# A change to a kernel

A Trainium2 kernel in raw Bass. Each change is traced through the code before it is run; then its result is given, and at the end why.

## The inputs

From the reference program:

~~~python
kernel_name = 'mk_pixart_seq_d2_seqx_r8_73e909'
~~~

The reference program's inputs, by name, type and shape:

~~~text
x: float32 [2, 512, 128]
ctx_1024: float32 [2, 77, 128]
cond_1024: float32 [2, 128]
L0_xcond_ln1_g: float32 [128]
L0_xcond_ln1_b: float32 [128]
L0_xcond_aff1_w: float32 [128, 256]
L0_xcond_aff1_b: float32 [256]
L0_xcond_ln2_g: float32 [128]
L0_xcond_ln2_b: float32 [128]
L0_xcond_aff2_w: float32 [128, 256]
L0_xcond_aff2_b: float32 [256]
L0_xcond_sa_qw: float32 [128, 128]
L0_xcond_sa_qb: float32 [128]
L0_xcond_sa_kw: float32 [128, 128]
L0_xcond_sa_kb: float32 [128]
L0_xcond_sa_vw: float32 [128, 128]
L0_xcond_sa_vb: float32 [128]
L0_xcond_sa_ow: float32 [128, 128]
L0_xcond_sa_ob: float32 [128]
L0_xcond_ca_qw: float32 [128, 128]
L0_xcond_ca_qb: float32 [128]
L0_xcond_ca_kw: float32 [128, 128]
L0_xcond_ca_kb: float32 [128]
L0_xcond_ca_vw: float32 [128, 128]
L0_xcond_ca_vb: float32 [128]
L0_xcond_ca_ow: float32 [128, 128]
L0_xcond_ca_ob: float32 [128]
L0_xcond_ffn_w1: float32 [128, 512]
L0_xcond_ffn_b1: float32 [512]
L0_xcond_ffn_w2: float32 [512, 128]
L0_xcond_ffn_b2: float32 [128]
L1_xcond_ln_gamma: float32 [128]
L1_xcond_ln_beta: float32 [128]
L1_xcond_Wq: float32 [128, 128]
L1_xcond_Wk: float32 [128, 128]
L1_xcond_Wv: float32 [128, 128]
L1_xcond_router_W: float32 [384, 3]
L1_xcond_router_b: float32 [3]
L1_xcond_e_w1: float32 [3, 384, 256]
L1_xcond_e_b1: float32 [3, 256]
L1_xcond_e_w2: float32 [3, 256, 128]
L1_xcond_e_b2: float32 [3, 128]
L1_xcond_gate_w1: float32 [384, 128]
L1_xcond_gate_b1: float32 [128]
L1_xcond_gate_w2: float32 [128, 128]
L1_xcond_gate_b2: float32 [128]
L1_xcond_out_w: float32 [128, 128]
L1_xcond_out_b: float32 [128]
~~~

## The kernel

This version passes the check below. Parts that the changes do not touch are left out, as marked.

~~~python
from contextlib import ExitStack
import concourse.bass as bass
from concourse import mybir
F32 = mybir.dt.float32
BF16 = mybir.dt.bfloat16
ALU = mybir.AluOpType
ACT = mybir.ActivationFunctionType
AX = mybir.AxisListType
B, L, D = 2, 512, 128
H, DH = 16, 8
LC = 77
DFF = 512
P = 128
QT = L // P
E, RH = 3, 256
RC = RH // P
NE = E * RC + 1
NF = DFF // P
EPS = 1e-5
SCALE = 1.0 / (DH ** 0.5)
SCALE1 = D ** -0.5
HEADS = 4
GROUPS = H // HEADS
PARTS = 3
Q_RUNS = [(0, 0, 3), (3, 1, 2), (5, 2, 1)]
K_RUNS = [(5, None, 1), (3, None, 2), (0, None, 3)]
STACK_DMAS = 16 * 3
STRIP_DMAS = 16 * 2
STACK = 6 * DH
STRIP = 64
VECTORS = [("ln1_g", 1), ("ln1_b", 1), ("aff1_b", 2), ("ln2_g", 1), ("ln2_b", 1), ("aff2_b", 2),
# ... lines 32 to 35 left out
EARLY = [("vec", sum(n for _, n in VECTORS)), ("aff1_w", 2 * D), ("sa_qw", D), ("sa_kw", D),
         ("sa_vw", D)]
LATE = [("ctxT", B * LC), ("ca_kw", D), ("ca_vw", D), ("Wk", D), ("WqT", D), ("Wv", D),
# ... lines 39 to 41 left out
def places(fields):
    at, out = 0, {}
    for name, n in fields:
        out[name] = at
        at += n
    return out, at
VEC_AT, _ = places(VECTORS)
EARLY_AT, EARLY_N = places(EARLY)
LATE_AT, LATE_N = places(LATE)
SELF, CROSS = 0, 1
TWO_ONES = 1 + 0x3F80 / 2 ** 23
EVENTS = (4 * QT, 4)
OPENING = 2
LEAD = 8
BLOCKS = [(kind, k) for k in range(H // 4) for kind in ("q", "k")]
BUILT = H // 4
FIRST = 4
K_SLOTS = (0, 1, 2, 0, 1, 0)
Q_SLOTS = (0, 0, 0, 1, 1, 2)
ROUND = (0, 1, "M", "M", 2, "V", 3, "M", "M")
WITH_V = ROUND.index("V")
RING = GROUPS
HIDDEN_RING = (3, 6)
CHUNKS = (NE - 1,) + tuple(range(NE - 1))
def plan():
    steps = []
# ... lines 68 to 72 left out
    def maxima(last_unit):
        if todo and units.index(todo[0][0]) < last_unit:
            u, e = todo.pop(0)
            steps.append(("maxima", u, e))
            if e == EVENTS[u[0]] - 1:
                steps.append(("split",) + u)
    def put(n, place, step):
        due.setdefault((n, place), []).append(step)
# ... lines 81 to 102 left out
    for n, step in ((3, "small_ln"), (4, "small_hidden"), (7, "small_router")):
# ... lines 104 to 107 left out
    for n, (unit, kt) in enumerate(rounds):
        kind, b, g = unit
        at = units.index(unit)
        last = kt == (QT if kind == SELF else 1) - 1
# ... lines 112 to 116 left out
            def group_maxima():
                for _ in range(EVENTS[CROSS]):
                    maxima(len(units))
# ... lines 120 to 147 left out
        if last and g % 2 == 1:
# ... lines 149 to 152 left out
            if r == 1:
# ... lines 154 to 156 left out
                if kind == SELF:
# ... lines 158 to 160 left out
                    if b == 0:
                        put(n + 7, len(ROUND) - 1, ("strips_q",))
        for place, token in enumerate(ROUND):
            for step in due.pop((n, place), []):
                if step[0] == "reach":
                    reach = step[1]
                else:
                    steps.append(step)
            if token == "M":
                maxima(reach)
            elif token == "V" and n and unit != (CROSS, 1, 0):
                steps.append(("values",) + rounds[n - 1] + (n - 1,))
            elif token == "V":
                pass
            else:
                steps.append(("scores", unit, kt, n, token))
                steps.append(("exps", unit, kt, n, token))
    steps += [("values",) + rounds[-1] + (len(rounds) - 1,), ("gather", CROSS, 1, 1)]
    steps += [("context", 0), ("natural", CROSS, 1, 1), ("hidden_x", 0, 0), ("normalise", CROSS, 1, 1)]
    steps += [("turn", CROSS, 1), ("hidden_x", 0, 1), ("context_probs", 0), ("project", CROSS, 1), ("residual", CROSS, 1)]
    steps += [("context_value", 0), ("norm", 0, 1), ("moments", 0, 1)]
    steps += [("hidden_ev", 0, 0), ("router", 0), ("hidden_ev", 0, 1)]
    steps += hidden(0, 2, 3)
    steps += [("centre", 0, 1), ("norm_back", 0, 1), ("router_probs", 0)]
    steps += hidden(0, 3, 4) + [("gate", 0)]
    steps += [("ffn1", 1, c) for c in range(NF)]
    steps += hidden(0, 4, 5) + [("expert", 0, 0)]
    steps += [("ffn2", 1, c) for c in range(NF)]
    steps += hidden(0, 5, 6) + [("tanh", 0), ("norm", 1, 1), ("moments", 1, 1)] + hidden(0, 6, 7)
    steps += [("expert", 0, 1), ("centre", 1, 1), ("expert", 0, 2), ("norm_back", 1, 1), ("context", 1), ("out", 0)]
    steps += [("hidden_x", 1, c) for c in range(3)] + [("context_probs", 1)]
    steps += [("hidden_x", 1, 3), ("context_value", 1), ("hidden_x", 1, 4), ("hidden_x", 1, 5)]
    steps += [("hidden_ev", 1, 0), ("router", 1), ("hidden_ev", 1, 1), ("hidden_ev", 1, 2), ("router_probs", 1)]
    steps += [("gate", 1), ("hidden_ev", 1, 3), ("expert", 1, 0), ("hidden_ev", 1, 4), ("tanh", 1), ("hidden_x", 1, 6)]
    steps += [("hidden_ev", 1, 5), ("expert", 1, 1), ("hidden_ev", 1, 6), ("expert", 1, 2), ("out", 1)]
    return steps
def hidden(b, first, end):
    return [(half, b, c) for c in range(first, end) for half in ("hidden_x", "hidden_ev")]
def counts(steps):
    seen, out = {}, []
    for s in steps:
        k = s[0]
        out.append(seen.get(k, 0))
        seen[k] = out[-1] + 1
    return out
def block_program(nc, x_nat, x_T, early, late, router_b, rows, out):
    steps = plan()
    nth = counts(steps)
    TURNS = {"mrows": "mT_out", "natural": "o_out", "turn": "oT_out", "project": "x_out",
             "queries": "rest_qx", "ctx_k": "kxf_out", "ctx_v": "v1_out", "small_ln": "ln_copied",
             "small_hidden": "hidden_copied", "small_router": "router_copied", "fold": "fold_out"}
    bank_reader, before = [], ("v_out", 2)
    for st, n in zip(steps, nth):
        bank_reader.append(before)
        if st == ("queries", 0):
            before = ("qxf_out", 1)
        elif st[0] in TURNS:
            before = (TURNS[st[0]], 1 if st[0] == "queries" else n + 1)
    event_at, ev = {}, 0
    for s in steps:
        if s[0] == "maxima":
            event_at[s[1:]] = ev
            ev += 1
        elif s[0] == "xblock" and s[1] % 2:
            event_at[s] = ev
            ev += 1
    norm_nth = {s[1:]: nth[i] for i, s in enumerate(steps) if s[0] == "norm"}
    residual_nth = {s[1:]: nth[i] for i, s in enumerate(steps) if s[0] == "residual"}
    ROUNDS = sum(s[0] == "scores" for s in steps) // HEADS
    CROSS_1 = ROUNDS - GROUPS
    split_nth = {s[1:]: nth[i] for i, s in enumerate(steps) if s[0] == "split"}
    mrows_nth = {s[1:]: nth[i] for i, s in enumerate(steps) if s[0] == "mrows"}
    queries_nth = {s[1]: nth[i] for i, s in enumerate(steps) if s[0] == "queries"}
    with ExitStack() as ctx:
        def sb(name, shape, dt=F32):
            return ctx.enter_context(nc.sbuf_tensor(name, shape, dt))
        def psum(name, shape, dt=F32):
            return ctx.enter_context(nc.psum_tensor(name, shape, dt))
        def sem(name):
            return ctx.enter_context(nc.semaphore(name))
        xn = sb("xn", [P, B * QT, D])
        xT = sb("xT", [P, B, L])
        w_early = sb("w_early", [P, EARLY_N])
# ... lines 244 to 259 left out
        QS = sb("QS", [P, B, H // 2, L], BF16)
        KS = sb("KS", [P, B, H // 2, L], BF16)
        QX = sb("QX", [P, B, H // 2, L], BF16)
        KX = sb("KX", [P, H // 2, B * LC], BF16)
# ... lines 264 to 273 left out
        VS = sb("VS", [P, B * QT, H, 32])
        VX = sb("VX", [LC, B, H, 32])
        PT = sb("PT", [P, 2, HEADS, L])
        negm = sb("negm", [P, RING, QT, 2, 2])
        mrest = sb("mrest", [P, RING, QT, 2, 2])
        mpart = sb("mpart", [P, RING, QT, 2, PARTS, 2], BF16)
        mT = sb("mT", [PARTS * HEADS, 2, L], BF16)
        U = sb("U", [P, 2, L])
        rden = sb("rden", [P, 2, QT, 8])
        O = sb("O", [P, QT, D])
        OT = sb("OT", [P, L])
        csa = sb("csa", [P, 2])
        kT1 = sb("kT1", [P, B * LC])
        kfold = sb("kfold", [P, B * LC])
        v1 = sb("v1", [LC, B, D])
        hbias = sb("hbias", [P, E * RC + 1, B])
        rbias = sb("rbias", [P, B, E])
        hT = VS[:, :, :, :].rearrange("p (b a) h c -> p b (a h c)", b=B).rearrange("p b (f t) -> p b f t", t=L)
        s1 = sb("s1", [P, B, QT, LC])
        mx1 = sb("mx1", [P, B, QT])
        sum1 = sb("sum1", [P, B, QT])
        rec1 = sb("rec1", [P, B, QT])
        p1T = sb("p1T", [LC, B, L])
        evT = sb("evT", [P, B, L])
        lg = sb("lg", [P, B, QT, E])
        rmx = sb("rmx", [P, B, QT])
        rsum = sb("rsum", [P, B, QT])
        rrec = sb("rrec", [P, B, QT])
        ehf = [w[:, :, :, :].rearrange("p b k t -> p (b k t)").bitcast(F32) for w in (QS, KS)]
        acc = PT[:, 0, 0:2, :]
        gT = PT[:, 0, 2:4, :]
        y = PT[:, 1, 0:2, :]
        S = psum("S", [P, 3, 512])
        ST = psum("ST", [P, 3, 512])
        UP = psum("UP", [P, 512])
        MB = psum("MB", [P, 512])
        MB16 = MB[:, :].bitcast(BF16)
        def bank(b, i):
            n = 4 * b + i
            if n < 4:
                return ST[:, n, :] if n < 3 else S[:, 2, :]
            return [S[:, 0, :], S[:, 1, :], UP[:, :], MB[:, :]][n - 4]
        def block_bank(n):
            if n < FIRST:
                return [ST[:, 2, :], S[:, 2, :], ST[:, 0, :], MB[:, :]][n]
            return [ST[:, 1, :], ST[:, 2, :], ST[:, 0, :]][(n - FIRST) % 3]
        def mlp_bank(b, c):
            return S[:, c % 2, :] if b == 0 else bank(b, c)
        def mlp_out_bank(b):
            return S[:, 0, :] if b == 0 else bank(b, 3)
        def eh(b, c):
            return ehf[b][:, c * L:(c + 1) * L]
        def norm_bank(site, b, i):
            return S[:, i, :] if (site, b) == (1, 0) else bank(b, i)
        def hidden_bank(b, c):
            if b == 0:
                return bank(0, c % HIDDEN_RING[0])
            return [bank(1, 0), bank(1, 1), bank(0, 2), bank(0, 3), bank(0, 0), bank(0, 1)][c % HIDDEN_RING[1]]
        def expert_bank(b, e):
            return [bank(0, 3), bank(0, 1), bank(0, 2)][e] if b == 0 else [bank(1, 3), bank(1, 1), bank(0, 2)][e]
        def gate_bank(b):
            return bank(0, 3) if b == 0 else bank(1, 2)
        scr_q = nc.dram_tensor("scr_q", [B + 1, 6, P, L], BF16, kind="Internal").ap()
        scr_k = nc.dram_tensor("scr_k", [B, 6, P, L], BF16, kind="Internal").ap()
        scr_kx = nc.dram_tensor("scr_kx", [6, P, B * LC], BF16, kind="Internal").ap()
        def ve(name, i=0, n=1):
            at = EARLY_AT["vec"] + VEC_AT[name] + i
            return w_early[:, at:at + n]
        def we(name, i=0, n=D):
            at = EARLY_AT[name] + i * D
            return w_early[:, at:at + n]
        def wl(name, i=0, n=D):
            at = LATE_AT[name] + i * D
            return w_late[:, at:at + n]
        names = """ld_x0 ld_x1 ld_early ld_qkv ld_xT ld_late ld_small ident16_set ident_set consts ones_set vs_set late_set zeros_set
            selq_zero selk_zero selq_set selk_set kones_set
            aff_ready aff_out stats_out rstd_in rstd_out bn_out normed_out normT_ready xnT_out0 xnT_out1
            q_ready k_ready v_ready q1_out k1_out v_out q2_out k2_out rest_q rest_k q3_out k3_out
            block_ready block_act block_dve qf_ready qf_out split1
            stack_q0 stack_k0 strips_0 stack_q1 stack_k1 stack_qx0 stack_kx strips_1_0 strips_1_1 strips_qx0_0 strips_qx0_1 xblock_ready xblock_act
            ctx_ready ctx_v_ready kxf_out split_x strips_kx vx_out kT1_out v1_out
            ln_ready hidden_ready router_ready ln_copied hidden_copied router_copied
            mod_step mod2_step mod2_out small_out
            s_ready max_out mp1 mp2 mparts mrows_ready mT_out mrows_in0 mrows_in1
            st_ready exp_out u_ready u_out nat_ready rden_out o_out turn_ready oT_out
            proj_ready x_out qx_ready qx1_out qxf_out split_qx rest_qx qx2_out qx3_out
            n_ready n_stats n_aggr n_var n_rstd n_normed nT_ready nT_out0 nT_out1
            f_ready f_out f2_ready x3_out l_s_ready l_max l_sub l_exp l_sum l_rec l_p l_pT l_pT_out
            l_ev l_ev_out r_ready r_lg r_mx r_sub r_exp r_sum r_rec r_p
            fold_ready fold_out x3_nat a0_step a0_out
            e_ready e_out gate_ready gate_sum gate_out expert_ready acc_step acc_out t_out y_out
            stored""".split()
        s = {n: sem(n) for n in names}
        block = ctx.enter_context(nc.Block())
        def stack(eng, scr, dense, runs, done, parts):
            for at, first, times in runs:
                name, n = parts[times - 1 if first is None else first]
                eng.wait_ge(s[name], n)
                if first is None:
                    src = dense[:, 0:times, :]
                else:
                    src = dense[:, first:first + 1, :].to_broadcast([P, times, dense.shape[2]])
                eng.dma_start(scr[at:at + times].rearrange("i p t -> p i t"), src).then_inc(done, 16)
        def strips(eng, dst, scr, done, k0=0, k1=H // 2):
            for q in range(2):
                src = scr[:, 64 * q:64 * q + 64, :].rearrange("i (d k) t -> i d k t", d=DH)
                eng.dma_start(dst[STRIP * q:STRIP * q + STACK, k0:k1, :].rearrange("p k t -> p (k t)"),
                              src[:, :, k0:k1, :].rearrange("i d k t -> i d (k t)")).then_inc(done, 16)
        @block.sync
        def _(sp):
            sp.dma_start(xn[:, 0:QT, :], x_nat[:, 0:QT, :]).then_inc(s["ld_x0"], 16)
            sp.dma_start(w_early[:, 0:EARLY_AT["sa_qw"]], early[:, 0:EARLY_AT["sa_qw"]]).then_inc(s["ld_early"], 16)
            sp.dma_start(w_early[:, EARLY_AT["sa_qw"]:], early[:, EARLY_AT["sa_qw"]:]).then_inc(s["ld_qkv"], 16)
            sp.dma_start(xn[:, QT:B * QT, :], x_nat[:, QT:B * QT, :]).then_inc(s["ld_x1"], 16)
            sp.dma_start(w_late[:, :], late).then_inc(s["ld_late"], 16)
            sp.dma_start(xT[:, :, :], x_T).then_inc(s["ld_xT"], 16)
            sp.dma_start(rb_row[:, :], router_b).then_inc(s["ld_small"], 16)
            sp.dma_start(wide_rows[:, :, :], rows).then_inc(s["ld_small"], 16)
            for i, step in enumerate(steps):
                if step[0] == "mrows":
                    kind, b, g = step[1:]
                    n = nth[i]
                    sp.wait_ge(s["mT_out"], n + 1)
                    dst = QS if kind == SELF else QX
                    for q in range(2):
                        row = STRIP * q + STACK
                        sp.dma_start(dst[row:row + PARTS, b, 2 * g:2 * g + 2, :],
                                     mT[2 * PARTS * q:2 * PARTS * (q + 1), n % 2, :]
                                     ).then_inc(s[f"mrows_in{n % 2}"], 16)
                elif step[0] == "stack1":
                    stack(sp, scr_q[1], part1[:, 0, :, :], Q_RUNS, s["stack_q1"], [("split1", x) for x in (1, 3, 4)])
                    stack(sp, scr_k[1], part1[:, 1, :, :], K_RUNS, s["stack_k1"], [("split1", x) for x in (5, 7, 8)])
                elif step[0] == "strips1":
                    k = step[1] * GROUPS
                    sp.wait_ge(s["stack_q1"], STACK_DMAS)
                    strips(sp, QS[:, 1, :, :], scr_q[1], s[f"strips_1_{step[1]}"], k, k + GROUPS)
                    sp.wait_ge(s["late_set"], 1)
                    sp.wait_ge(s["stack_k1"], STACK_DMAS)
                    strips(sp, KS[:, 1, :, :], scr_k[1], s[f"strips_1_{step[1]}"], k, k + GROUPS)
                elif step[0] == "stack_x":
                    stack(sp, scr_kx, partx[:, :, :], K_RUNS, s["stack_kx"], [("split_x", x) for x in (1, 3, 4)])
                elif step[0] == "strips_x":
                    sp.wait_ge(s["ones_set"], 2)
                    sp.wait_ge(s["stack_kx"], STACK_DMAS)
                    strips(sp, KX[:, :, :], scr_kx, s["strips_kx"])
            for b in range(B):
                for half in range(2):
                    sp.wait_ge(s["y_out"], 2 * b + half + 1)
                    sp.dma_start(out[b, half * L // 2:(half + 1) * L // 2, :].rearrange("(t p) d -> p t d", p=P),
                                 y[:, b, half * L // 2:(half + 1) * L // 2].rearrange("p (t d) -> p t d", d=D)
                                 ).then_inc(s["stored"], 16)
            sp.wait_ge(s["stored"], 2 * 16 * B)
        @block.gpsimd
        def _(pool):
            g = nc.gpsimd
            def select_ones(t, n, sem, pattern):
                pool.wait_ge(s["zeros_set"], n)
                g.affine_select(out=t, in_=t, compare_op=ALU.not_equal, fill=1.0, base=0, pattern=pattern,
                                channel_multiplier=1).then_inc(sem, 1)
# ... lines 433 to 438 left out
            def ones_columns(t, sem):
                v = t.rearrange("p a (r s j) c -> p (a r) s j c", s=2, j=HEADS)
                for sl in range(2):
                    g.memset(v[:, :, sl, :, 16 * sl + DH], 1.0).then_inc(sem, 1)
# ... lines 443 to 448 left out
            def parts_of(full, dense, sem, n):
                g.tensor_copy(dense[:, 0, :], full).then_inc(sem, 1)
                pool.wait_ge(sem, n + 1)
                g.tensor_tensor(full, full, dense[:, 0, :], ALU.subtract).then_inc(sem, 1)
                pool.wait_ge(sem, n + 2)
                g.tensor_copy(dense[:, 1, :], full).then_inc(sem, 1)
                pool.wait_ge(sem, n + 3)
                g.tensor_tensor(dense[:, 2, :], full, dense[:, 1, :], ALU.subtract).then_inc(sem, 1)
            for i, step in enumerate(steps):
# ... lines 458 to 509 left out
                elif step[0] == "small_router":
# ... lines 511 to 515 left out
                    g.tensor_scalar(lnA[:, 1, :], aff[:, 1, 0, :], ve("ln2_g"), None, ALU.mult)
                    g.tensor_scalar(lnB[:, 1, :], aff[:, 1, 0, :], ve("ln2_b"), None, ALU.mult).then_inc(s["mod2_step"], 1)
                    pool.wait_ge(s["mod2_step"], 2)
                    g.tensor_tensor(lnB[:, 1, :], lnB[:, 1, :], aff[:, 1, 1, :], ALU.add).then_inc(s["mod2_out"], 1)
                    at = 2 * B
                    g.tensor_tensor(csa[:, 0:1], smalls[:, at:at + 1], ve("sa_ob"), ALU.add)
# ... lines 522 to 535 left out
        def _(pe):
# ... lines 537 to 545 left out
            def warm():
                for _ in range(OPENING):
                    mm(UP[:, :], ident16[:, :], wide, start=True, stop=True)
            warm()
            def turn_in(b, dst):
                for t in range(QT):
                    pe.wait_ge(s["normed_out"], b * QT + t + 1)
                    last = nc.tensor.transpose(dst[:, t * P:(t + 1) * P], normed[:, b * QT + t, :], ident[:, :])
                last.then_inc(s["normT_ready"], 1)
            def project_v(b, dst):
                for t in range(QT):
                    last = mm(dst[:, t * P:(t + 1) * P], xnT[:, b, t * P:(t + 1) * P], we("sa_vw"), start=True, stop=True)
                last.then_inc(s["v_ready"], 1)
# ... lines 559 to 564 left out
            def block_part(n, p):
                kind, k = BLOCKS[n]
                sel, j = (selq, 0) if kind == "q" else (selk, 1)
                return mm(block_bank(n), sel[:, p, k, :], part[:, j, p, :], start=(p == 0), stop=(p == PARTS - 1))
# ... lines 569 to 571 left out
            for p, (qs, ks) in enumerate((("q1_out", "k1_out"), ("q2_out", "k2_out"), ("q3_out", "k3_out"))):
                for j, done in enumerate((qs, ks)):
                    pe.wait_ge(s[done], 1)
                    for n in range(j, FIRST, 2):
                        last = block_part(n, p)
# ... lines 577 to 656 left out
            for i, step in enumerate(steps):
# ... lines 658 to 675 left out
                elif kind == "xblock":
# ... lines 677 to 689 left out
                    for p, out in enumerate(("qx1_out", "qx2_out", "qx3_out")):
                        if k == 0:
                            pe.wait_ge(s[out], 1)
                        last = mm(dst, selq[:, p, k, :], part[:, 0, p, :], start=(p == 0), stop=(p == PARTS - 1))
                    last.then_inc(s[done], 1)
                elif kind == "turn_in":
                    turn_in(1, UP[:, :])
# ... lines 697 to 712 left out
                elif kind == "ctx_k":
                    pe.wait_ge(s["ld_late"], 16)
                    ctxT = wl("ctxT", 0, B * LC)
                    mm(MB[:, 0:B * LC], wl("ca_kw"), ctxT, start=True, stop=True)
                    mm(MB[:, B * LC:2 * B * LC], wl("Wk"), ctxT, start=True, stop=True).then_inc(s["ctx_ready"], 1)
                elif kind == "ctx_v":
                    for b in range(B):
# ... lines 720 to 723 left out
                elif kind == "small_ln":
# ... lines 725 to 730 left out
                    mm(MB[:, at:at + 1], wl("sa_ow"), ve("sa_vb"), start=True, stop=True)
                    mm(MB[:, at + 1:at + 2], wl("ca_ow"), ve("ca_vb"), start=True, stop=True).then_inc(s["ln_ready"], 1)
                elif kind == "small_hidden":
                    for c in range(E * RC + 1):
# ... lines 735 to 775 left out
                elif kind == "project":
                    pe.wait_ge(s["oT_out"], nth[i] + 1)
                    mm(MB[:, :], wl("sa_ow" if step[1] == SELF else "ca_ow"), OT[:, :], start=True, stop=True).then_inc(s["proj_ready"], 1)
                elif kind == "queries":
                    b = step[1]
                    pe.wait_ge(s["x_out"], b + 1)
                    mm(MB[:, :], wl("ca_qw"), xT[:, b, :], start=True, stop=True).then_inc(s["qx_ready"], 1)
                elif kind == "norm":
                    site, b = step[1:]
# ... lines 785 to 801 left out
                elif kind == "ffn1":
# ... lines 803 to 807 left out
                    elif b == 0 and c >= 2:
                        pe.wait_ge(s["f_out"], c - 1)
                    mm(mlp_bank(b, c), wl("ffn_w1", c), xnT[:, b, :], start=True, stop=True).then_inc(s["f_ready"], 1)
                elif kind == "ffn2":
                    b, c = step[1:]
                    pe.wait_ge(s["f_out"], NF * (b + 1) if c == 0 else NF * b + c + 1)
                    last = mm(mlp_out_bank(b), wl("ffn_w2", c), hT[:, b, c, :], start=(c == 0), stop=(c == NF - 1))
                    if c == NF - 1:
                        last.then_inc(s["f2_ready"], 1)
                elif kind == "context":
# ... lines 818 to 821 left out
                    for t in range(QT):
                        last = mm(bank(b, 2)[:, t * LC:(t + 1) * LC], xnT[:, b, t * P:(t + 1) * P],
                                  kfold[:, b * LC:(b + 1) * LC], start=True, stop=True)
                    last.then_inc(s["l_s_ready"], 1)
                elif kind == "context_probs":
                    b = step[1]
                    pe.wait_ge(s["l_p"], b + 1)
                    for t in range(QT):
                        last = nc.tensor.transpose(bank(b, 3)[0:LC, t * P:(t + 1) * P], s1[:, b, t, :], ident[:, :])
                    last.then_inc(s["l_pT"], 1)
                elif kind == "context_value":
                    b = step[1]
                    pe.wait_ge(s["l_pT_out"], b + 1)
                    mm(bank(b, 2), v1[:, b, :], p1T[:, b, :], start=True, stop=True).then_inc(s["l_ev"], 1)
                elif kind == "router":
                    b = step[1]
                    pe.wait_ge(s["l_ev_out"], b + 1)
                    for t in range(QT):
                        o = bank(b, 3)[:, t * E:(t + 1) * E]
                        mm(o, xnT[:, b, t * P:(t + 1) * P], router_w(w_late, 0), start=True, stop=False)
                        last = mm(o, evT[:, b, t * P:(t + 1) * P], router_w(w_late, 1), start=False, stop=True)
                    last.then_inc(s["r_ready"], 1)
                elif kind == "hidden_x":
                    b, at = step[1:]
                    if at >= HIDDEN_RING[b]:
                        pe.wait_ge(s["e_out"], b * NE + at - HIDDEN_RING[b] + 1)
                    elif b == 1 and at >= 2:
                        pe.wait_ge(*((s["acc_out"], 3), (s["acc_out"], 1), (s["e_out"], NE), (s["acc_out"], 2))[at - 2])
                    mm(hidden_bank(b, at), e_w1(wl, CHUNKS[at], 0), xnT[:, b, :], start=True, stop=False)
                elif kind == "hidden_ev":
                    b, at = step[1:]
                    pe.wait_ge(s["l_ev_out"], b + 1)
                    mm(hidden_bank(b, at), e_w1(wl, CHUNKS[at], 1), evT[:, b, :], start=False, stop=True).then_inc(s["e_ready"], 1)
                elif kind == "gate":
                    b = step[1]
                    pe.wait_ge(s["e_out"], b * NE + 1)
                    if b == 0:
                        pe.wait_ge(s["r_lg"], 1)
                    for t in range(QT):
                        last = mm(gate_bank(b)[:, t * D:(t + 1) * D], eh(b, NE - 1)[:, t * P:(t + 1) * P], wl("gate_w2"), start=True, stop=True)
                    last.then_inc(s["gate_ready"], 1)
                elif kind == "expert":
                    b, e = step[1:]
                    if e == 0:
                        pe.wait_ge(s["fold_out"], 3)
                        pe.wait_ge(*((s["gate_sum"], 1), (s["r_lg"], B))[b])
                    pe.wait_ge(s["e_out"], b * NE + CHUNKS.index(RC * e + RC - 1) + 1)
                    for t in range(QT):
                        for r in range(RC):
                            last = mm(expert_bank(b, e)[:, t * D:(t + 1) * D], eh(b, RC * e + r)[:, t * P:(t + 1) * P],
                                      wl("e_w2", RC * e + r), start=(r == 0), stop=(r == RC - 1))
                    last.then_inc(s["expert_ready"], 1)
        @block.scalar
        def _(act):
            a = nc.scalar.activation
            def first_part(ps, bias, dense, out_sem):
                a(dense, ps, ACT.Identity, bias=bias).then_inc(out_sem, 1)
            act.wait_ge(s["ident16_set"], 1)
            act.wait_ge(s["selk_zero"], 1)
            for slot, p in enumerate(K_SLOTS):
                nc.scalar.copy(slot_of(selk, p, slot), dense_columns(ident16)).then_inc(s["selk_set"], 1)
            act.wait_ge(s["ld_early"], 16)
            act.wait_ge(s["aff_out"], 1)
            act.wait_ge(s["normT_ready"], 1)
            a(xnT[:, 0, :], ST[:, 0, :], ACT.Identity, bias=lnB[:, 0, 0:1], scale=lnA[:, 0, 0:1]).then_inc(s["xnT_out0"], 1)
            def values_out(b, ps):
                act.wait_ge(s["v_ready"], b + 1)
                act.wait_ge(s["vs_set"], 3 * b + 3)
                dst = VS[:, b * QT:(b + 1) * QT, :, :].rearrange("p a (r s j) c -> p (a r) s j c", s=2, j=HEADS)
                src = ps.rearrange("p (ar s j d) -> p ar s j d", s=2, j=HEADS, d=DH)
                for sl in range(2):
                    nc.scalar.copy(dst[:, :, sl, :, 16 * sl:16 * sl + DH], src[:, :, sl, :, :]).then_inc(s["v_out"], 1)
            act.wait_ge(s["q_ready"], 1)
            first_part(S[:, 0, :], ve("sa_qb"), part[:, 0, 0, :], s["q1_out"])
            act.wait_ge(s["k_ready"], 1)
            first_part(S[:, 1, :], ve("sa_kb"), part[:, 1, 0, :], s["k1_out"])
            act.wait_ge(s["rest_q"], 1)
            nc.scalar.copy(part[:, 0, 1, :], rest[:, 0, :]).then_inc(s["q2_out"], 1)
            act.wait_ge(s["rest_k"], 1)
            nc.scalar.copy(part[:, 1, 1, :], rest[:, 1, :]).then_inc(s["k2_out"], 1)
            def block_out(n, ready):
                kind, k = BLOCKS[n]
                act.wait_ge(s["block_ready"], ready)
                if kind == "q":
                    a(QS[:, 0, k, :], block_bank(n), ACT.Identity).then_inc(s["block_act"], 1)
                else:
                    a(KS[:, 0, k, :], block_bank(n), ACT.Identity, bias=kones[:, :]).then_inc(s["block_act"], 1)
# ... lines 909 to 911 left out
            block_out(3, 4)
            for i, step in enumerate(steps):
                kind = step[0]
                if kind == "exps":
# ... lines 916 to 920 left out
                    act.wait_ge(s["st_ready"], k + 1)
                    a(PT[0:rows, n % 2, j, :], ST[0:rows, k % 3, :], ACT.Exp, scale=SCALE).then_inc(s["exp_out"], 1)
                elif kind == "block":
                    block_out(step[1], step[1] + 1)
# ... lines 925 to 1003 left out
                elif kind == "context_probs":
                    b = step[1]
                    act.wait_ge(s["l_pT"], b + 1)
                    nc.scalar.copy(p1T[:, b, :], bank(b, 3)[0:LC, :]).then_inc(s["l_pT_out"], 1)
                elif kind == "context_value":
                    b = step[1]
                    act.wait_ge(s["l_ev"], b + 1)
                    nc.scalar.copy(evT[:, b, :], bank(b, 2)).then_inc(s["l_ev_out"], 1)
                elif kind == "router":
                    b = step[1]
                    act.wait_ge(s["r_sub"], b + 1)
                    a(lg[:, b, :, :], lg[:, b, :, :], ACT.Exp).then_inc(s["r_exp"], 1)
                elif kind == "hidden_ev":
                    b, at = step[1:]
                    c = CHUNKS[at]
                    act.wait_ge(s["e_ready"], nth[i] + 1)
                    a(eh(b, c), hidden_bank(b, at), ACT.Silu, bias=hbias[:, c, b:b + 1]).then_inc(s["e_out"], 1)
                elif kind == "fold" and step[1] < 2:
                    at, n = 4 * step[1], min(4, E * RC - 4 * step[1]) * D
                    act.wait_ge(s["fold_ready"], step[1] + 1)
                    nc.scalar.copy(wl("e_w2", at, n), MB[:, 0:n]).then_inc(s["fold_out"], 1)
                elif kind == "moments" and step[1] == 1:
                    b = step[2]
                    act.wait_ge(s["n_stats"], nth[i] + 1)
                    nc.scalar.copy(xn[:, b * QT:(b + 1) * QT, :], norm_bank(1, b, 0).rearrange("p (t d) -> p t d", d=D)).then_inc(s["x3_nat"], 1)
                elif kind == "tanh":
                    b = step[1]
                    act.wait_ge(s["gate_sum"], b + 1)
                    a(gT[:, b, :], gT[:, b, :], ACT.Tanh, scale=0.5).then_inc(s["gate_out"], 1)
        @block.vector
        def _(dve):
# ... lines 1035 to 1040 left out
            v.tensor_reduce(kones[:, :], ident16[:, :].rearrange("p (q c) -> p q c", q=2)[:, :, STACK:STACK + PARTS],
                            AX.XY, ALU.add).then_inc(s["kones_set"], 1)
            def moments_in(b):
                dve.wait_ge(s[f"ld_x{b}"], 16)
                for t in range(b * QT, (b + 1) * QT):
                    v.bn_stats(stats[:, t, :], xn[:, t, :]).then_inc(s["bn_out"], 1)
                for t in range(b * QT, (b + 1) * QT):
                    dve.wait_ge(s["bn_out"], t + 1)
                    last = v.bn_aggr(mv[:, t, :], stats[:, t, :])
                last.then_inc(s["stats_out"], 1)
                dve.wait_ge(s["stats_out"], b + 1)
                v.tensor_scalar(rstd[:, b * QT:(b + 1) * QT], mv[:, b * QT:(b + 1) * QT, 1], EPS, None, ALU.add).then_inc(s["rstd_in"], 1)
            def normalise_in(b):
                dve.wait_ge(s["rstd_out"], b + 1)
                for t in range(b * QT, (b + 1) * QT):
                    v.tensor_scalar(normed[:, t, :], xn[:, t, :], mv[:, t, 0:1], rstd[:, t:t + 1],
                                    ALU.subtract, ALU.mult).then_inc(s["normed_out"], 1)
            moments_in(0)
            normalise_in(0)
# ... lines 1060 to 1062 left out
            def later_parts(ps, bias, dense, rem, n, outs):
                first, r, second, third = [s[x] for x in outs]
                dve.wait_ge(first, n)
                v.scalar_tensor_tensor(rem, ps, bias, dense[:, 0, :], ALU.add, ALU.subtract).then_inc(r, 1)
                dve.wait_ge(r, n)
                v.tensor_copy(dense[:, 1, :], rem).then_inc(second, 1)
                dve.wait_ge(second, n)
                v.tensor_tensor(dense[:, 2, :], rem, dense[:, 1, :], ALU.subtract).then_inc(third, 1)
            for j, (first, bias, r) in enumerate((("q1_out", "sa_qb", "rest_q"), ("k1_out", "sa_kb", "rest_k"))):
                dve.wait_ge(s[first], 1)
                v.scalar_tensor_tensor(rest[:, j, :], S[:, j, :], ve(bias), part[:, j, 0, :], ALU.add, ALU.subtract).then_inc(s[r], 1)
                if j == 0:
                    normalise_in(1)
# ... lines 1076 to 1079 left out
            dve.wait_ge(s["kones_set"], 1)
            v.tensor_scalar(KS[:, 0, 0, :], block_bank(1), kones[:, :], None, ALU.add).then_inc(s["block_dve"], 1)
            for i, step in enumerate(steps):
                kind = step[0]
# ... lines 1084 to 1115 left out
                elif kind == "residual":
# ... lines 1117 to 1119 left out
                    if n == 0:
                        dve.wait_ge(s["ld_xT"], 16)
                        dve.wait_ge(s["small_out"], 1)
                    v.scalar_tensor_tensor(xT[:, b, :], MB[:, :], csa[:, k:k + 1], xT[:, b, :], ALU.add, ALU.add).then_inc(s["x_out"], 1)
                elif step == ("rests", 1):
                    later_parts(MB[:, :], ve("ca_qb"), part[:, 0, :, :], rest[:, 0, :], 1,
                                ("qx1_out", "rest_qx", "qx2_out", "qx3_out"))
                elif kind == "moments":
# ... lines 1128 to 1137 left out
                    dve.wait_ge(s["n_aggr"], n + 1)
                    v.tensor_scalar(rstd[:, b * QT:(b + 1) * QT], mv[:, b * QT:(b + 1) * QT, 1], EPS, None, ALU.add).then_inc(s["n_var"], 1)
                elif kind == "centre":
                    site, b = step[1:]
                    dve.wait_ge(s["n_rstd"], norm_nth[site, b] + 1)
                    if site:
                        dve.wait_ge(s["x3_nat"], b + 1)
                    for t in range(QT):
                        k = b * QT + t
# ... lines 1147 to 1150 left out
                elif kind == "ffn2" and step[2] == NF - 1:
                    b = step[1]
                    dve.wait_ge(s["f2_ready"], b + 1)
                    v.scalar_tensor_tensor(xT[:, b, :], mlp_out_bank(b), ve("ffn_b2"), xT[:, b, :], ALU.add, ALU.add).then_inc(s["x3_out"], 1)
                elif kind == "context":
                    b = step[1]
                    sc = bank(b, 2)[:, 0:QT * LC].rearrange("p (t k) -> p t k", t=QT)
                    dve.wait_ge(s["l_s_ready"], b + 1)
                    v.tensor_reduce(mx1[:, b, :], sc, AX.X, ALU.max).then_inc(s["l_max"], 1)
                    dve.wait_ge(s["l_max"], b + 1)
                    v.tensor_tensor(s1[:, b, :, :], sc, mx1[:, b, :].unsqueeze(2).to_broadcast([P, QT, LC]), ALU.subtract).then_inc(s["l_sub"], 1)
                elif kind == "context_probs":
                    b = step[1]
                    dve.wait_ge(s["l_exp"], b + 1)
                    v.tensor_reduce(sum1[:, b, :], s1[:, b, :, :], AX.X, ALU.add).then_inc(s["l_sum"], 1)
                    dve.wait_ge(s["l_sum"], b + 1)
                    v.reciprocal(rec1[:, b, :], sum1[:, b, :]).then_inc(s["l_rec"], 1)
                    dve.wait_ge(s["l_rec"], b + 1)
                    v.tensor_tensor(s1[:, b, :, :], s1[:, b, :, :], rec1[:, b, :].unsqueeze(2).to_broadcast([P, QT, LC]), ALU.mult).then_inc(s["l_p"], 1)
                elif kind == "router":
                    b = step[1]
                    dve.wait_ge(s["r_ready"], b + 1)
                    v.tensor_tensor(lg[:, b, :, :], bank(b, 3)[:, 0:QT * E].rearrange("p (t e) -> p t e", t=QT),
                                    rbias[:, b, :].unsqueeze(1).to_broadcast([P, QT, E]), ALU.add).then_inc(s["r_lg"], 1)
                    dve.wait_ge(s["r_lg"], b + 1)
                    v.tensor_reduce(rmx[:, b, :], lg[:, b, :, :], AX.X, ALU.max).then_inc(s["r_mx"], 1)
                    dve.wait_ge(s["r_mx"], b + 1)
                    v.tensor_tensor(lg[:, b, :, :], lg[:, b, :, :], rmx[:, b, :].unsqueeze(2).to_broadcast([P, QT, E]), ALU.subtract).then_inc(s["r_sub"], 1)
                elif kind == "router_probs":
                    b = step[1]
                    dve.wait_ge(s["r_exp"], b + 1)
                    v.tensor_reduce(rsum[:, b, :], lg[:, b, :, :], AX.X, ALU.add).then_inc(s["r_sum"], 1)
                    dve.wait_ge(s["r_sum"], b + 1)
                    v.reciprocal(rrec[:, b, :], rsum[:, b, :]).then_inc(s["r_rec"], 1)
                    dve.wait_ge(s["r_rec"], b + 1)
                    v.tensor_tensor(lg[:, b, :, :], lg[:, b, :, :], rrec[:, b, :].unsqueeze(2).to_broadcast([P, QT, E]), ALU.mult).then_inc(s["r_p"], 1)
                    dve.wait_ge(s["r_p"], b + 1)
                    dve.wait_ge(s["fold_out"], 3)
                    for t in range(QT):
                        last = v.tensor_scalar(acc[:, b, t * D:(t + 1) * D], b2f[:, 0, :], lg[:, b, t, 0:1], None, ALU.mult)
                    last.then_inc(s["a0_step"], 1)
                    for e in range(1, E):
                        dve.wait_ge(s["a0_step"], 2 * b + e)
                        for t in range(QT):
                            at = acc[:, b, t * D:(t + 1) * D]
                            last = v.scalar_tensor_tensor(at, b2f[:, e, :], lg[:, b, t, e:e + 1], at, ALU.mult, ALU.add)
                        last.then_inc(s["a0_step" if e < E - 1 else "a0_out"], 1)
                elif kind == "fold" and step[1] == 2:
                    dve.wait_ge(s["fold_ready"], 3)
                    dve.wait_ge(s["ld_small"], 32)
                    v.tensor_tensor(b2f[:, :, :], MB[:, 0:E * D].rearrange("p (e d) -> p e d", e=E),
                                    wide_rows[:, 1, :].unsqueeze(1).to_broadcast([P, E, D]), ALU.add).then_inc(s["fold_out"], 1)
                elif kind == "gate":
                    b = step[1]
                    dve.wait_ge(s["gate_ready"], b + 1)
                    v.tensor_tensor(gT[:, b, :].rearrange("p (t d) -> p t d", d=D), gate_bank(b).rearrange("p (t d) -> p t d", d=D),
                                    wide_rows[:, 0, :].unsqueeze(1).to_broadcast([P, QT, D]), ALU.add).then_inc(s["gate_sum"], 1)
                elif kind == "expert":
                    b, e = step[1:]
                    dve.wait_ge(s["expert_ready"], b * E + e + 1)
                    dve.wait_ge(*((s["a0_out"], b + 1) if e == 0 else (s["acc_out"], b * E + e)))
                    for t in range(QT):
                        at = acc[:, b, t * D:(t + 1) * D]
                        last = v.scalar_tensor_tensor(at, expert_bank(b, e)[:, t * D:(t + 1) * D], lg[:, b, t, e:e + 1], at, ALU.mult, ALU.add)
                    last.then_inc(s["acc_out"], 1)
                elif kind == "out":
                    b = step[1]
                    dve.wait_ge(s["acc_out"], E * (b + 1))
                    dve.wait_ge(s["gate_out"], b + 1)
                    halves = [slice(h * L // 2, (h + 1) * L // 2) for h in range(2)]
                    for h in halves:
                        v.scalar_tensor_tensor(y[:, b, h], gT[:, b, h], 1.0, acc[:, b, h], ALU.add, ALU.mult).then_inc(s["t_out"], 1)
                    dve.wait_ge(s["x3_nat"], b + 1)
                    for n, h in enumerate(halves):
                        dve.wait_ge(s["t_out"], 2 * b + n + 1)
                        v.scalar_tensor_tensor(y[:, b, h].rearrange("p (t d) -> p t d", d=D), y[:, b, h].rearrange("p (t d) -> p t d", d=D),
                                               0.5, xn[:, b * QT + 2 * n:b * QT + 2 * n + 2, :], ALU.mult, ALU.add).then_inc(s["y_out"], 1)
def e_w1(wl, c, part):
    if c == E * RC:
        return wl("gate_w1", part)
    return wl("e_w1", (part * E + c // RC) * RC + c % RC)
def router_w(w_late, part):
    at = LATE_AT["router_W"] + part * E
    return w_late[:, at:at + E]
def slot_of(sel, p, slot):
    return sel[:, p, :, :].rearrange("p k (q c) -> p k q c", q=2)[:, :, :, slot * DH:(slot + 1) * DH]
def dense_columns(ident16):
    return ident16[:, :].rearrange("p (q d k) -> p k q d", q=2, d=DH)
def last_round(steps, gather):
    _, kind, b, r = gather
    return max(s[3] for s in steps if s[0] == "values" and s[1] == (kind, b, 2 * r + 1))
def modulation(dve, v, s, aff, lnA, lnB, ps, ve, site, bias, g, bb, out_sem):
    for i in range(2):
        last = v.tensor_scalar(aff[:, site, i, :], ps[:, B * i:B * i + B], ve(bias, i), None, ALU.add)
    last.then_inc(s["mod_step"], 1)
    dve.wait_ge(s["mod_step"], 2 * site + 1)
    v.tensor_scalar(lnA[:, site, :], aff[:, site, 0, :], ve(g), None, ALU.mult)
    v.tensor_scalar(lnB[:, site, :], aff[:, site, 0, :], ve(bb), None, ALU.mult).then_inc(s["mod_step"], 1)
    dve.wait_ge(s["mod_step"], 2 * site + 2)
    v.tensor_tensor(lnB[:, site, :], lnB[:, site, :], aff[:, site, 1, :], ALU.add).then_inc(out_sem, 1)
def kernel(**inputs):
    import numpy as np
# ... lines 1253 to 1262 left out
    def wide(w):
        n = w.shape[0] // P
        return w.reshape(n, P, -1).transpose(1, 0, 2).reshape(P, -1)
    vec = np.concatenate([(a["cond_1024"] if n == "cond" else a[n]).reshape(k, P).T for n, k in VECTORS], axis=1)
    late = dict(a, ctxT=a["ctx_1024"].reshape(B * LC, D).T, WqT=a["Wq"].T, ffn_w2=wide(a["ffn_w2"]),
                router_W=wide(a["router_W"]), gate_w1=wide(a["gate_w1"]),
                e_w1=a["e_w1"].reshape(E, 3, P, RH).transpose(2, 1, 0, 3).reshape(P, -1),
                e_w2=a["e_w2"].reshape(E * RH, D).T)
    feeds = {
        "x_nat": a["x"].reshape(B * QT, P, D).transpose(1, 0, 2),
# ... lines 1273 to 1280 left out
    args = [nc.dram_tensor(k, v.shape, mybir.dt.from_np(v.dtype), kind="ExternalInput").ap() for k, v in feeds.items()]
    out = nc.dram_tensor("out_T", (B, L, D), F32, kind="ExternalOutput").ap()
# ... lines 1283 to 1286 left out
~~~

## The check

Each version is built for the chip and then run in the instruction-level simulator with its race detector on. The run must end, and the outputs must be finite and agree with the reference within bounds. A version can fail by a data race, a semaphore race, a deadlock, NaN or inf, wrong values, a read of memory that it has not written, or a refusal by the build. The simulator fills memory that was never written with NaN and refuses most reads of bytes that still belong to an earlier tile. The race detector takes semaphore waits and drains, with what follows from them, as order. Queue order serves between TensorE's matmuls and transposes, except in the row-tile case below; on another engine it does not order a compute instruction's write after an earlier compute instruction's read, whatever the distance. It also counts as data races, when nothing orders them, two engines on one PSUM bank and 32-partition quadrant, reads included; two matmuls from different row tiles of one tiling mode into one bank and quadrant; and two Pool instructions in which different Q7 cores both read or both write the same 16 partitions, the cores being counted from each operand's start partition. A wait on an engine's compute instruction covers its earlier compute instructions. Most reads of SBUF or PSUM bytes last written under another tensor's name are refused, padding included.

## Change 1, to the kernel above

~~~diff
--- before.py
+++ after.py
@@ -191,8 +191,8 @@
     steps += [("hidden_x", 1, c) for c in range(3)] + [("context_probs", 1)]
     steps += [("hidden_x", 1, 3), ("context_value", 1), ("hidden_x", 1, 4), ("hidden_x", 1, 5)]
     steps += [("hidden_ev", 1, 0), ("router", 1), ("hidden_ev", 1, 1), ("hidden_ev", 1, 2), ("router_probs", 1)]
-    steps += [("gate", 1), ("hidden_ev", 1, 3), ("expert", 1, 0), ("hidden_ev", 1, 4), ("tanh", 1), ("hidden_x", 1, 6)]
-    steps += [("hidden_ev", 1, 5), ("expert", 1, 1), ("hidden_ev", 1, 6), ("expert", 1, 2), ("out", 1)]
+    steps += [("gate", 1), ("hidden_ev", 1, 3), ("expert", 1, 0), ("tanh", 1), ("hidden_ev", 1, 4), ("hidden_x", 1, 6)]
+    steps += [("shares",), ("hidden_ev", 1, 5), ("hidden_ev", 1, 6), ("last_expert", 1), ("last_expert", 2)]
     return steps
 def hidden(b, first, end):
     return [(half, b, c) for c in range(first, end) for half in ("hidden_x", "hidden_ev")]
@@ -303,6 +303,7 @@
         acc = PT[:, 0, 0:2, :]
         gT = PT[:, 0, 2:4, :]
         y = PT[:, 1, 0:2, :]
+        share = PT[:, 1, 2:4, :]
         S = psum("S", [P, 3, 512])
         ST = psum("ST", [P, 3, 512])
         UP = psum("UP", [P, 512])
@@ -331,6 +332,8 @@
             return [bank(1, 0), bank(1, 1), bank(0, 2), bank(0, 3), bank(0, 0), bank(0, 1)][c % HIDDEN_RING[1]]
         def expert_bank(b, e):
             return [bank(0, 3), bank(0, 1), bank(0, 2)][e] if b == 0 else [bank(1, 3), bank(1, 1), bank(0, 2)][e]
+        def last_bank(e, t):
+            return bank(0, 0) if (e, t // 2) == (2, 1) else expert_bank(1, e)
         def gate_bank(b):
             return bank(0, 3) if b == 0 else bank(1, 2)
         scr_q = nc.dram_tensor("scr_q", [B + 1, 6, P, L], BF16, kind="Internal").ap()
@@ -361,7 +364,7 @@
             f_ready f_out f2_ready x3_out l_s_ready l_max l_sub l_exp l_sum l_rec l_p l_pT l_pT_out
             l_ev l_ev_out r_ready r_lg r_mx r_sub r_exp r_sum r_rec r_p
             fold_ready fold_out x3_nat a0_step a0_out
-            e_ready e_out gate_ready gate_sum gate_out expert_ready acc_step acc_out t_out y_out
+            e_ready e_out gate_ready gate_sum gate_out expert_ready close_step acc_out t_out y_out
             stored""".split()
         s = {n: sem(n) for n in names}
         block = ctx.enter_context(nc.Block())
@@ -871,6 +874,15 @@
                             last = mm(expert_bank(b, e)[:, t * D:(t + 1) * D], eh(b, RC * e + r)[:, t * P:(t + 1) * P],
                                       wl("e_w2", RC * e + r), start=(r == 0), stop=(r == RC - 1))
                     last.then_inc(s["expert_ready"], 1)
+                elif kind == "last_expert":
+                    e = step[1]
+                    pe.wait_ge(s["e_out"], NE + CHUNKS.index(RC * e + RC - 1) + 1)
+                    for t in range(QT):
+                        for r in range(RC):
+                            last = mm(last_bank(e, t)[:, t * D:(t + 1) * D], eh(1, RC * e + r)[:, t * P:(t + 1) * P],
+                                      wl("e_w2", RC * e + r), start=(r == 0), stop=(r == RC - 1))
+                        if t % 2:
+                            last.then_inc(s["expert_ready"], 1)
         @block.scalar
         def _(act):
             a = nc.scalar.activation
@@ -1213,6 +1225,30 @@
                         at = acc[:, b, t * D:(t + 1) * D]
                         last = v.scalar_tensor_tensor(at, expert_bank(b, e)[:, t * D:(t + 1) * D], lg[:, b, t, e:e + 1], at, ALU.mult, ALU.add)
                     last.then_inc(s["acc_out"], 1)
+                elif kind == "shares":
+                    dve.wait_ge(s["gate_out"], B)
+                    v.tensor_scalar(gT[:, 1, :], gT[:, 1, :], 1.0, 0.5, ALU.add, ALU.mult).then_inc(s["close_step"], 1)
+                    dve.wait_ge(s["close_step"], 1)
+                    dve.wait_ge(s["acc_out"], E + 1)
+                    v.tensor_tensor(y[:, 1, :], gT[:, 1, :], acc[:, 1, :], ALU.mult).then_inc(s["close_step"], 1)
+                    for e in range(1, E):
+                        v.tensor_tensor(share[:, e - 1, :].rearrange("p (t d) -> p t d", d=D), gT[:, 1, :].rearrange("p (t d) -> p t d", d=D),
+                                        lg[:, 1, :, e].unsqueeze(2).to_broadcast([P, QT, D]), ALU.mult).then_inc(s["close_step"], 1)
+                    dve.wait_ge(s["close_step"], 2)
+                    dve.wait_ge(s["x3_nat"], B)
+                    v.tensor_tensor(y[:, 1, :].rearrange("p (t d) -> p t d", d=D), y[:, 1, :].rearrange("p (t d) -> p t d", d=D),
+                                    xn[:, QT:B * QT, :], ALU.add).then_inc(s["close_step"], 1)
+                elif kind == "last_expert":
+                    e = step[1]
+                    halves = [slice(h * L // 2, (h + 1) * L // 2) for h in range(2)]
+                    dve.wait_ge(s["close_step"], E - 1 + e)
+                    done = E + 2 + 4 * (e - 1)
+                    for n, h in enumerate(halves):
+                        dve.wait_ge(s["expert_ready"], E + 2 * e + n)
+                        v.tensor_tensor(share[:, e - 1, h], share[:, e - 1, h], last_bank(e, 2 * n)[:, h], ALU.mult).then_inc(s["close_step"], 1)
+                    for n, h in enumerate(halves):
+                        dve.wait_ge(s["close_step"], done + n + 1)
+                        v.tensor_tensor(y[:, 1, h], y[:, 1, h], share[:, e - 1, h], ALU.add).then_inc(s["close_step" if e == 1 else "y_out"], 1)
                 elif kind == "out":
                     b = step[1]
                     dve.wait_ge(s["acc_out"], E * (b + 1))
~~~

### Trace

1. The diff, hunk by hunk.
 - Plan: `("tanh", 1)` moves ahead of `("hidden_ev", 1, 4)`. `("expert", 1, 1)`, `("expert", 1, 2)` and `("out", 1)` go, and `shares`, `last_expert` 1 and `last_expert` 2 come in.
 - `share = PT[:, 1, 2:4, :]` is a new view of `PT`.
 - `last_bank(e, t)` is new: `bank(0, 0)` for e=2, t=2..3, otherwise `expert_bank(1, e)`.
 - Semaphore name `acc_step` is replaced by `close_step`.
 - TensorE gains a `last_expert` branch, with `expert_ready` incremented after each pair of t.
 - VectorE gains `shares` and `last_expert` branches on `gT`, `y`, `share`, `lg`, `xn`, `acc`, `close_step` and `y_out`.

2. Plan order on ScalarE. Its sequence is now `hidden_ev` 1,3; `tanh` 1; `hidden_ev` 1,4; 1,5; 1,6. The tanh waits `gate_sum` 2, which VectorE's `gate` step gives after `gate_ready` 2. TensorE's `gate` 1 precedes all this in its own queue and needs only `e_out` 8 for b=1. Could the move deadlock? VectorE's `gate` 1 follows `router_probs` 1, which needs `r_exp` 2, issued by ScalarE's earlier `router` step. No cycle appears. `hidden_x` 1,6 waits `e_out` 7+6-6+1 = 8, reached by `hidden_ev` 1,0.

3. Banks. `bank(b, i)` numbers n=4b+i: ST0, ST1, ST2, S2, S0, S1, UP, MB. For b=1, `hidden_bank` gives at=0 S0, 1 S1, 2 ST2, 3 S2, 4 ST0, 5 ST1, 6 S0. `last_bank` gives e=1: S1 for all four t; e=2: ST2 for t=0,1 and ST0 for t=2,3.

4. Are the hidden rows in those banks evacuated before they are overwritten? `CHUNKS` is (6,0,1,2,3,4,5). For e=1, the index of chunk 3 is 4, so the wait is `e_out` 7+5 = 12. S1's at=1 leaves at 9. For e=2, chunk 5 has index 6, so the wait is 14. ST2 left at 10 and ST0 at 12. ScalarE's reads are therefore done, and the `eh` chunks feeding the matmuls are written.

5. Count of `expert_ready`. Batch 0 gives 3 and `expert` 1,0 gives 4. `last_expert` 1 gives 5 after t=0,1 and 6 after t=2,3. `last_expert` 2 gives 7 and 8. VectorE waits `E + 2 * e + n`: e=1 waits 5 then 6, e=2 waits 7 then 8. The counts match the halves.

6. Does the half-wise read of e=1 share a bank with later writes? On reaching 5, VectorE runs `v.tensor_tensor(share[:, e - 1, h], share[:, e - 1, h], last_bank(e, 2 * n)[:, h], ALU.mult)` with e=1, n=0. That reads S1 columns 0..255 on all 128 partitions.
 Meanwhile TensorE, having attached the increment to t=1's second matmul, goes straight on to t=2 and t=3. Those four matmuls write S1 columns 256..511, again on 128 partitions. No wait lies between t=1 and t=2 in the TensorE branch.

7. Does anything else order that pair? The VectorE read would have to wait for 6, or TensorE's t=2 would have to wait for VectorE.
 - VectorE's preceding waits are `close_step` 3, its own semaphore, and in `shares` `gate_out` 2, `acc_out` 4 and `x3_nat` 2. None is raised by TensorE after t=3, nor by an engine that waited for t=3.
 - TensorE's only wait in this step is `e_out` 12, from ScalarE, whose chain does not include this multiply.
 So the S1 read at 5 and the S1 writes for t=2,3 are unordered. The columns are disjoint, but the Trainium skill's PSUM page says that a TensorE write and a VectorE read of one bank and 32-partition quadrant at the same time collide even at disjoint columns. The check counts this as a data race.

8. The same question for e=2: n=0 reads ST2 at 7 while t=2,3 write ST0. Different banks, so clean. For n=1 the wait is 8, after ST0's last matmul. For e=1, n=1 the wait is 6, and TensorE then writes ST2 and ST0, not S1. Only the first half of e=1 is exposed.

9. `close_step` values. `shares` gives 1 for gT, 2 for y=gT*acc, 3 and 4 for the two shares, and 5 for y+xn. e=1 waits 3, so share 0 is done; `done` is 3+2 = 5, its multiplies give 6 and 7, and the adds wait 6 and 7, which also cover 5. The adds give 8 and 9. e=2 waits 4; `done` is 9, the multiplies give 10 and 11, and the adds wait for those, covering 8 and 9. All increments come from VectorE, so no semaphore race is seen.

10. Bytes of `share`. `PT` is one tensor name. Its earlier users in the printed code are ScalarE's exps, and VectorE's wait on `gate_out` 2 covers ScalarE's earlier work. VectorE has also waited on TensorE steps well after the attention values, through `expert_ready` 4. The write before read comes from `shares` itself, with `close_step` 1 held before gT is used. `lg` was finished at `r_p`, which VectorE waited for in `router_probs`.

11. Formula. gT becomes (1+tanh)/2; y = gT*acc with `acc_out` 4 = E+1, that is bias plus expert 0, then x3 is added; shares gT*lg_e multiply experts 1 and 2. This equals the old 0.5*(1+tanh)*acc + xn. Operands are legal: at most one PSUM tensor input each, with the outputs in SBUF.

12. Output. `y_out` is 2 from batch 0, then 3 and 4 from `last_expert` 2. SP waits 3 and 4 for batch 1, so the store completes. No printed line uses `acc_step`; the printed branches leave no dangling wait.

13. Weighing. Values, counts and termination hold on the printed lines. The one fault is in the first half of `last_expert` 1: VectorE reads S1 at `expert_ready` 5 while TensorE's t=2,3 matmuls into S1 are ordered with it by nothing. It follows from the wait graph, not from timing. The forecast is a PSUM bank conflict reported as a data race.

Verdict before the run: it fails with a data race (chance of passing: 4 in 100).

### Result

The version failed with a data race.

~~~text
PsumBankConflict: PSUM bank conflict (core 0): DVE READ(S) and the earlier PE WRITE(S) both use PSUM bank 1, partitions 0-31, and nothing orders them: the earlier instruction is PE instruction #969 and engine DVE is only synchronized with PE instructions through #965.
Prior Instruction I-2343 :  PE Matmult out=[dt.float32@S_set+896:[[1536, 128], [1, 128]]] in=[dt.float32@w_late_set+5155:[[6179, 128], [1, 128]], dt.float32@KS_set+1920:[[4096, 128], [1, 128]]] start_tensor_calc=False stop_tensor_calc=True tile_size=(128, 128) tile_position=(0, 0)  update:S[expert_ready]++1
Current Instruction I-3611 : DVE TensorTensor wait:S[expert_ready]>=5 out=[dt.float32@PT_set+3072:[[4096, 128], [1, 256]]] in=[dt.float32@PT_set+3072:[[4096, 128], [1, 256]], dt.float32@S_set+512:[[1536, 128], [1, 256]]] op=AluOpType.mult  update:S[close_step]++1
~~~

## Trying a fix

Steps 6 and 7 found it: PE #969, the write at `S_set+896`, is unordered with the DVE read at `S_set+512`, released by `expert_ready` 5 and synchronized through #965. The second half of e=1 needs its own bank; `bank(0, 3)`, evacuated at `e_out` 11, keeps the half-wise release.

~~~diff
--- before.py
+++ after.py
@@ -334,5 +334,5 @@
             return [bank(0, 3), bank(0, 1), bank(0, 2)][e] if b == 0 else [bank(1, 3), bank(1, 1), bank(0, 2)][e]
         def last_bank(e, t):
-            return bank(0, 0) if (e, t // 2) == (2, 1) else expert_bank(1, e)
+            return [bank(0, 3), bank(0, 0)][e - 1] if t // 2 else expert_bank(1, e)
         def gate_bank(b):
             return bank(0, 3) if b == 0 else bank(1, 2)
~~~

The e=1 halves now use S1 and S2, the e=2 halves ST2 and ST0, so no bank is written while VectorE reads it. S2 held hidden row 3, read out at `e_out` 11, and the matmuls wait for 12. Both sides take the bank from `last_bank`; no count changes. The risk is a second fault in the `close_step` chain or in the reuse of `PT`, hidden so far; the waits recounted there hold. Chance of passing: 92 in 100.

The patched version passed the check.

The pass confirms that, with S2 taking t=2 and t=3 of e=1, the check finds the read and writes ordered or apart, and the values agree; the patched version was not run on a chip. The patch cures the fault and keeps the half-wise start, at the cost of one more bank. Making both e=1 multiplies wait for `expert_ready` 6 would also mend it, but give up that overlap.

## Why change 1 failed

The rule is the check's: two engines on one PSUM bank and quadrant need an order, even at disjoint columns; the Trainium skill's PSUM page agrees. Before the change, `expert` also filled one bank, but raised its single increment after all t. On a chip the overlap would be harmful: the page reports `PSUM_COLLISION` and wrong data in colliding reads. Whether the two would overlap in time on a chip was not measured.

The trace in hindsight. Steps 6 and 7 decided it and hold. The patched version, which keeps all the other new lines, settles the doubts closed in steps 2, 9, 11 and 12 for the simulator. Step 10's account of `PT` leans partly on the attention `values` lines, which are partly left out. Step 8 correctly cleared e=2, whose halves the patch leaves in their banks.

To carry over. When one completion increment of a PSUM result is split into several so that VectorE can start early, check that the matmuls still to come write a different bank or quadrant from the part being read, or are ordered with that read by a wait; disjoint columns of one bank are not enough.
